# Two stacked cross-attention layers with residuals over a batch

A Trainium2 kernel in Tile, and a series of changes to it. Each change is traced through the code, then its result is given.

For each batch the kernel keeps eight residual tiles `xt` in SBUF, transposes the context into `ct`, and runs a LayerNorm attention layer followed by an RMS-norm attention layer with rotary, length-normalised queries and keys. `pair0` handles two 64-wide heads at a time with a maximum-subtracted softmax, and `half1` handles eight 32-wide heads per call with bounded scores, accumulating values and sums of exponentials on TensorE. PSUM is split into two two-bank slots of tag `s` for scores and four one-bank slots of tag `bank` for everything else. ScalarE evaluates the exponentials, VectorE and GpSimd do most of the elementwise work, and DMAs run on the `nc.sync` and `nc.scalar` queues. All semaphores are generated from the recorded tile accesses, and a slot passes to a new tile only after every access to its earlier tile.

## The inputs

The reference program's inputs, by name, type and shape:

~~~text
x: float32 [4, 1024, 512]
ctx_768: float32 [4, 1024, 384]
L0_xattn_Wq: float32 [512, 1024]
L0_xattn_Wk: float32 [384, 1024]
L0_xattn_Wv: float32 [384, 1024]
L0_xattn_Wo: float32 [1024, 512]
L0_xattn_bo: float32 [512]
L0_xattn_gamma: float32 [512]
L0_xattn_beta: float32 [512]
L1_xattn_norm_w: float32 [512]
L1_xattn_wq: float32 [512, 512]
L1_xattn_wkv: float32 [384, 1024]
L1_xattn_wout: float32 [512, 512]
~~~

## The kernel

This version passes the check below.

~~~python
from contextlib import ExitStack
import numpy as np
import concourse.bass as bass
import concourse.tile as tile
from concourse import mybir
from concourse._compat import with_exitstack
from concourse.masks import make_identity
F32 = mybir.dt.float32
AF = mybir.ActivationFunctionType
ALU = mybir.AluOpType
AX = mybir.AxisListType
P = 128
S = 1024
NT = S // P
DQ = 512
NQ = DQ // P
DC = 384
NC_ = DC // P
H = 16
HD0 = 64
INNER = H * HD0
NPAIR = INNER // P
HD1 = 32
NGRP = DQ // P
EPS = 1e-5
EPS_L2 = 1e-12
@with_exitstack
def xattn_kernel(ctx: ExitStack, tc: tile.TileContext, a: dict, out: bass.AP):
    nc = tc.nc
    x, c = a["x"], a["ctx_768"]
    B = x.shape[0]
    const = ctx.enter_context(tc.tile_pool(name="const", bufs=1))
    wts = ctx.enter_context(tc.tile_pool(name="wts", bufs=1))
    sb = ctx.enter_context(tc.tile_pool(name="sb", bufs=2))
    ps_s = ctx.enter_context(tc.tile_pool(name="ps_s", bufs=2, space=bass.MemoryType.PSUM))
    ps_1 = ctx.enter_context(tc.tile_pool(name="ps_1", bufs=4, space=bass.MemoryType.PSUM))
    def bank(name):
        return ps_1.tile([P, 512], F32, tag="bank", name=name)
    ident = const.tile([P, P], F32, name="ident")
    make_identity(nc, ident)
    ones = const.tile([P, HD0], F32, name="ones")
    nc.gpsimd.memset(ones, 1.0)
    nhalf = const.tile([P, 16], F32, name="nhalf")
    nc.gpsimd.memset(nhalf, -0.5)
    cols = const.tile([P, 3, NQ], F32, name="cols")
    for i, n in enumerate(("gamma", "beta", "norm_w")):
        nc.scalar.dma_start(cols[:, i, :], a[n])
    bo = const.tile([P, DQ], F32, name="bo")
    nc.scalar.dma_start(bo, a["bo"].partition_broadcast(P))
    cos = const.tile([P, NT, HD1], F32, name="cos")
    nc.scalar.dma_start(cos, a["cos"])
    sin = const.tile([P, NT, HD1], F32, name="sin")
    nc.scalar.dma_start(sin, a["sin"])
    wkv = wts.tile([P, NC_, 2 * DQ], F32, name="wkv")
    wq1 = wts.tile([P, NQ, DQ], F32, name="wq1")
    wo0 = wts.tile([P, NPAIR, DQ], F32, name="wo0")
    wo1 = wts.tile([P, NGRP, DQ], F32, name="wo1")
    def load_resident():
        nc.scalar.dma_start(wo0, a["Wo"].rearrange("(n p) m -> p n m", p=P))
        nc.scalar.dma_start(wkv, a["wkv"].rearrange("(n p) m -> p n m", p=P))
        nc.scalar.dma_start(wq1, a["wq"].rearrange("(n p) m -> p n m", p=P))
        nc.scalar.dma_start(wo1, a["wout"].rearrange("(n p) m -> p n m", p=P))
    def rsqrt(o, v):
        nc.gpsimd.tensor_tensor(o, v, nhalf[:, : v.shape[1]], ALU.pow)
    def project_T(dst, w, src, nk, name):
        for h in range(2):
            pp = bank(f"{name}_{h}")
            for k in range(nk):
                nc.tensor.matmul(pp, w[:, k, :], src[h][:, k, :], start=k == 0, stop=k == nk - 1)
            nc.any.tensor_copy(dst[:, h * 512 : (h + 1) * 512], pp)
    def add_projection(xt, lhs, w, t, n, name):
        pp = bank(name)
        for i in range(n):
            nc.tensor.matmul(pp, lhs[i][:, t * P : (t + 1) * P], w[:, i, :], start=i == 0, stop=i == n - 1)
        nc.vector.tensor_add(xt, xt, pp)
    def load_batch(b):
        xt = []
        ct = []
        for h in range(2):
            for t in range(4 * h, 4 * h + 4):
                xt.append(sb.tile([P, DQ], F32, tag="x", bufs=8, name=f"x_{b}_{t}"))
                nc.sync.dma_start(xt[t], x[b, t * P : (t + 1) * P, :])
            raw = sb.tile([P, 4, DC], F32, tag="wide", bufs=3, name=f"c_{b}_{h}")
            nc.sync.dma_start(raw, c[b, h * 512 : (h + 1) * 512, :].rearrange("(t p) d -> p t d", p=P))
            cT = sb.tile([P, NC_, 512], F32, tag="ctxT", bufs=2, name=f"cT_{b}_{h}")
            for k in range(NC_):
                pp = bank(f"ptc_{b}_{h}_{k}")
                for t in range(4):
                    nc.tensor.transpose(pp[:, t * P : (t + 1) * P], raw[:, t, k * P : (k + 1) * P], ident)
                nc.any.tensor_copy(cT[:, k, :], pp)
            ct.append(cT)
        return xt, ct
    def norm_T(xt, b, layer):
        res = []
        for h in range(2):
            xh = sb.tile([P, 4, DQ], F32, tag="wide", bufs=3, name=f"xh{layer}_{b}_{h}")
            rs = sb.tile([P, 4], F32, tag="rs", bufs=2, name=f"rs{layer}_{b}_{h}")
            if layer == 0:
                mv = sb.tile([P, 4, 2], F32, tag="mv", bufs=2, name=f"mv_{b}_{h}")
                for t in range(4):
                    st = sb.tile([P, 6], F32, tag="st", bufs=2, name=f"st_{b}_{h}_{t}")
                    nc.vector.bn_stats(st, xt[4 * h + t])
                    nc.vector.bn_aggr(mv[:, t, :], st)
                ve = sb.tile([P, 4], F32, tag="ve", bufs=2, name=f"ve_{b}_{h}")
                nc.gpsimd.tensor_scalar(ve, mv[:, :, 1], 1.0, EPS, ALU.mult, ALU.add)
                rsqrt(rs, ve)
                for t in range(4):
                    nc.vector.tensor_scalar(
                        xh[:, t, :], xt[4 * h + t], mv[:, t, 0:1], rs[:, t : t + 1], ALU.subtract, ALU.mult
                    )
                    nc.gpsimd.tensor_add(xt[4 * h + t], xt[4 * h + t], bo)
            else:
                ss = sb.tile([P, 4], F32, tag="ve", bufs=2, name=f"ss_{b}_{h}")
                for t in range(4):
                    nc.scalar.activation(xh[:, t, :], xt[4 * h + t], AF.Square, accum_out=ss[:, t : t + 1])
                ms = sb.tile([P, 4], F32, tag="ms", bufs=2, name=f"ms_{b}_{h}")
                nc.gpsimd.tensor_scalar(ms, ss, 1.0 / DQ, EPS, ALU.mult, ALU.add)
                rsqrt(rs, ms)
                for t in range(4):
                    nc.vector.tensor_scalar_mul(xh[:, t, :], xt[4 * h + t], rs[:, t : t + 1])
            hT = sb.tile([P, NQ, 512], F32, tag="hT", bufs=2, name=f"hT{layer}_{b}_{h}")
            for k in range(NQ):
                pp = bank(f"pth{layer}_{b}_{h}_{k}")
                for t in range(4):
                    nc.tensor.transpose(pp[:, t * P : (t + 1) * P], xh[:, t, k * P : (k + 1) * P], ident)
                if layer == 0:
                    nc.scalar.activation(
                        hT[:, k, :], pp, AF.Identity, bias=cols[:, 1, k : k + 1], scale=cols[:, 0, k : k + 1]
                    )
                else:
                    nc.vector.tensor_scalar_mul(hT[:, k, :], pp, cols[:, 2, k : k + 1])
            res.append(hT)
        return res
    def load_pair_weights(b, p):
        w = sb.tile([P, NQ + 2 * NC_, P], F32, tag="wpair", bufs=2, name=f"w_{b}_{p}")
        f = slice(p * P, (p + 1) * P)
        nc.sync.dma_start(w[:, :NQ, :], a["Wq"][:, f].rearrange("(n p) m -> p n m", p=P))
        nc.sync.dma_start(w[:, NQ : NQ + NC_, :], a["Wk"][:, f].rearrange("(n p) m -> p n m", p=P))
        nc.sync.dma_start(w[:, NQ + NC_ :, :], a["Wv"][:, f].rearrange("(n p) m -> p n m", p=P))
        return w
    QB = 256
    def pair0(b, p, hT, ct):
        w = load_pair_weights(b, p)
        n = f"{b}_{p}"
        kT = sb.tile([P, S], F32, tag="qk", bufs=5, name=f"kT0_{n}")
        project_T(kT, w[:, NQ : NQ + NC_, :], ct, NC_, f"pk0_{n}")
        v = sb.tile([P, NT, P], F32, tag="v", bufs=2, name=f"v0_{n}")
        for h in range(2):
            pp = bank(f"pv0_{n}_{h}")
            for t in range(4):
                for k in range(NC_):
                    nc.tensor.matmul(
                        pp[:, t * P : (t + 1) * P],
                        ct[h][:, k, t * P : (t + 1) * P],
                        w[:, NQ + NC_ + k, :],
                        start=k == 0,
                        stop=k == NC_ - 1,
                    )
            nc.any.tensor_copy(v[:, 4 * h : 4 * h + 4, :].rearrange("p t f -> p (t f)"), pp)
        qT = sb.tile([P, S], F32, tag="qk", bufs=5, name=f"qT0_{n}")
        project_T(qT, w[:, :NQ, :], hT, NQ, f"pq0_{n}")
        vals = sb.tile([P, S], F32, tag="vals", bufs=5, name=f"vals0_{n}")
        for qb in range(S // QB):
            eT = [sb.tile([P, NT, QB], F32, tag="wide", bufs=3, name=f"eT_{n}_{qb}_{j}") for j in range(2)]
            rT = bank(f"rT_{n}_{qb}")
            for i in range(QB // P):
                q0 = qb * QB + i * P
                rb = sb.tile([P, P], F32, tag="rb", bufs=2, name=f"rb_{n}_{qb}_{i}")
                sc = []
                for j in range(2):
                    sc.append(ps_s.tile([P, S], F32, tag="s", name=f"s0_{n}_{qb}_{i}_{j}"))
                r = [slice(j * HD0, (j + 1) * HD0) for j in range(2)]
                for kb in range(2):
                    for j in range(2):
                        nc.tensor.matmul(
                            sc[j][:, kb * 512 : (kb + 1) * 512],
                            qT[r[j], q0 : q0 + P],
                            kT[r[j], kb * 512 : (kb + 1) * 512],
                            start=True,
                            stop=True,
                        )
                for j in range(2):
                    m = sb.tile([P, 1], F32, tag="m", bufs=4, name=f"m_{n}_{qb}_{i}_{j}")
                    nc.vector.tensor_reduce(m, sc[j], AX.X, ALU.max, negate=True)
                    e = sb.tile([P, S], F32, tag="e", bufs=3, name=f"e0_{n}_{qb}_{i}_{j}")
                    l = sb.tile([P, 1], F32, tag="l", bufs=4, name=f"l_{n}_{qb}_{i}_{j}")
                    nc.scalar.activation(e, sc[j], AF.Exp, bias=m, accum_out=l)
                    li = sb.tile([P, 1], F32, tag="li", bufs=4, name=f"li_{n}_{qb}_{i}_{j}")
                    nc.vector.reciprocal(li, l)
                    nc.gpsimd.tensor_scalar(rb[:, r[j]], ones, li, HD0**-0.5, ALU.mult, ALU.mult)
                    for g in range(2):
                        pp = bank(f"pe_{n}_{qb}_{i}_{j}_{g}")
                        for k in range(4):
                            nc.tensor.transpose(
                                pp[:, k * P : (k + 1) * P], e[:, (4 * g + k) * P : (4 * g + k + 1) * P], ident
                            )
                        to = eT[j][:, 4 * g : 4 * g + 4, i * P : (i + 1) * P]
                        of = pp.rearrange("p (k q) -> p k q", q=P)
                        if g == 0:
                            nc.vector.tensor_copy(to, of)
                        else:
                            nc.scalar.copy(to, of)
                nc.tensor.transpose(rT[:, i * P : (i + 1) * P], rb, ident)
            rs = sb.tile([P, QB], F32, tag="rTs", bufs=2, name=f"rTs_{n}_{qb}")
            nc.scalar.copy(rs, rT[:, :QB])
            av = bank(f"av_{n}_{qb}")
            for k in range(NT):
                for j in range(2):
                    nc.tensor.matmul(av[r[j], :QB], v[:, k, r[j]], eT[j][:, k, :], start=k == 0, stop=k == NT - 1)
            nc.vector.tensor_mul(vals[:, qb * QB : (qb + 1) * QB], av[:, :QB], rs)
        return vals
    TH = 2
    FH = DQ // 2
    def rotated_T(dst, src, nk, w, half, name):
        for t0 in range(0, NT, TH):
            pp = bank(f"{name}_p{t0}")
            for i in range(TH):
                t = t0 + i
                for k in range(nk):
                    nc.tensor.matmul(
                        pp[:, i * FH : (i + 1) * FH],
                        src[t // 4][:, k, (t % 4) * P : (t % 4 + 1) * P],
                        w[:, k, half * FH : (half + 1) * FH],
                        start=k == 0,
                        stop=k == nk - 1,
                    )
            hd = HD1 // 2
            def heads(ap):
                return ap.rearrange("p (t h d) -> p t h d", t=TH, d=HD1)
            def spread(ap):
                return ap.unsqueeze(2).to_broadcast([P, TH, FH // HD1, ap.shape[2]])
            c_, s_ = cos[:, t0 : t0 + TH, :], sin[:, t0 : t0 + TH, :]
            t1 = sb.tile([P, TH * FH], F32, tag="t1", bufs=2, name=f"{name}_a{t0}")
            t2 = sb.tile([P, TH * FH], F32, tag="t2", bufs=2, name=f"{name}_b{t0}")
            nc.vector.tensor_mul(heads(t1), heads(pp), spread(c_))
            nc.vector.tensor_mul(heads(t2)[:, :, :, :hd], heads(pp)[:, :, :, hd:], spread(s_[:, :, :hd]))
            nc.vector.tensor_mul(heads(t2)[:, :, :, hd:], heads(pp)[:, :, :, :hd], spread(s_[:, :, hd:]))
            nc.gpsimd.tensor_add(t1, t1, t2)
            nc.gpsimd.tensor_mul(t2, t1, t1)
            nh = TH * FH // HD1
            ss = sb.tile([P, nh], F32, tag="ss", bufs=2, name=f"{name}_s{t0}")
            nc.vector.tensor_reduce(ss, t2.rearrange("p (h d) -> p h d", d=HD1), AX.X, ALU.add)
            sm = sb.tile([P, nh], F32, tag="sm", bufs=2, name=f"{name}_m{t0}")
            nc.gpsimd.tensor_scalar_max(sm, ss, EPS_L2 * EPS_L2)
            ri = sb.tile([P, nh], F32, tag="ri", bufs=2, name=f"{name}_r{t0}")
            rsqrt(ri, sm)
            nc.gpsimd.tensor_mul(
                t2.rearrange("p (h d) -> p h d", d=HD1),
                t1.rearrange("p (h d) -> p h d", d=HD1),
                ri.unsqueeze(2).to_broadcast([P, nh, HD1]),
            )
            pt = bank(f"{name}_t{t0}")
            for g in range(2):
                for i in range(TH):
                    nc.tensor.transpose(
                        pt[:, (g * TH + i) * P : (g * TH + i + 1) * P],
                        t2[:, i * FH + g * P : i * FH + (g + 1) * P],
                        ident,
                    )
            for g in range(2):
                nc.any.tensor_copy(dst[g][:, t0 * P : (t0 + TH) * P], pt[:, g * TH * P : (g + 1) * TH * P])
    def half1(b, half, ct, xnT):
        n = f"{b}_{half}"
        kT = [sb.tile([P, S], F32, tag="qk", bufs=5, name=f"kT1_{n}_{g}") for g in range(2)]
        rotated_T(kT, ct, NC_, wkv, half, f"k1_{n}")
        v = [sb.tile([P, NT, 4, 2, HD1], F32, tag="v", bufs=2, name=f"v1_{n}_{g}") for g in range(2)]
        for g in range(2):
            nc.gpsimd.memset(v[g][:, :, :, 1, :], 1.0)
        for t0 in range(0, NT, TH):
            pp = bank(f"pv1_{n}_{t0}")
            for i in range(TH):
                t = t0 + i
                for k in range(NC_):
                    nc.tensor.matmul(
                        pp[:, i * FH : (i + 1) * FH],
                        ct[t // 4][:, k, (t % 4) * P : (t % 4 + 1) * P],
                        wkv[:, k, DQ + half * FH : DQ + (half + 1) * FH],
                        start=k == 0,
                        stop=k == NC_ - 1,
                    )
            for g in range(2):
                nc.any.tensor_copy(
                    v[g][:, t0 : t0 + TH, :, 0, :],
                    pp.rearrange("p (t g h d) -> p g t h d", t=TH, g=2, d=HD1)[:, g],
                )
        qT = [sb.tile([P, S], F32, tag="qk", bufs=5, name=f"qT1_{n}_{g}") for g in range(2)]
        rotated_T(qT, xnT, NQ, wq1, half, f"q1_{n}")
        res = []
        for g in range(2):
            o = sb.tile([P, S], F32, tag="vals", bufs=5, name=f"o1_{n}_{g}")
            for qb in range(2):
                q = slice(qb * 512, (qb + 1) * 512)
                av = [bank(f"av1_{n}_{g}_{qb}_{u}") for u in range(2)]
                for k in range(NT):
                    es = []
                    sc = [ps_s.tile([P, 2, 512], F32, tag="s", name=f"s1_{n}_{g}_{qb}_{k}_{u}") for u in range(2)]
                    for j in range(4):
                        r = slice(j * HD1, (j + 1) * HD1)
                        nc.tensor.matmul(
                            sc[j // 2][:, j % 2, :],
                            kT[g][r, k * P : (k + 1) * P],
                            qT[g][r, q],
                            start=True,
                            stop=True,
                        )
                    for u in range(2):
                        e = sb.tile([P, 2, 512], F32, tag="e", bufs=3, name=f"e1_{n}_{g}_{qb}_{k}_{u}")
                        nc.scalar.activation(e, sc[u], AF.Exp, scale=float(np.sqrt(np.float32(HD1))))
                        es.append(e)
                    for j in range(4):
                        u, r = j // 2, slice(j % 2 * 2 * HD1, (j % 2 + 1) * 2 * HD1)
                        nc.tensor.matmul(
                            av[u][r, :],
                            v[g][:, k, j].rearrange("p c d -> p (c d)"),
                            es[u][:, j % 2, :],
                            start=k == 0,
                            stop=k == NT - 1,
                        )
                for j in range(4):
                    u, r0 = j // 2, j % 2 * 2 * HD1
                    rc = sb.tile([P, 512], F32, tag="t1", bufs=2, name=f"rc_{n}_{g}_{qb}_{j}")
                    nc.vector.reciprocal(rc[r0 : r0 + HD1], av[u][r0 + HD1 : r0 + 2 * HD1, :])
                    nc.vector.tensor_mul(o[j * HD1 : (j + 1) * HD1, q], av[u][r0 : r0 + HD1, :], rc[r0 : r0 + HD1])
            res.append(o)
        return res
    for b in range(B):
        xt, ct = load_batch(b)
        hT = norm_T(xt, b, 0)
        for h in range(2):
            vals = [pair0(b, p, hT, ct) for p in range(4 * h, 4 * h + 4)]
            if b == 0 and h == 0:
                load_resident()
            for t in range(NT):
                add_projection(xt[t], vals, wo0[:, 4 * h : 4 * h + 4, :], t, 4, f"po0_{b}_{h}_{t}")
        xnT = norm_T(xt, b, 1)
        o = half1(b, 0, ct, xnT) + half1(b, 1, ct, xnT)
        for t in range(NT):
            add_projection(xt[t], o, wo1, t, NGRP, f"po1_{b}_{t}")
            nc.sync.dma_start(out[b, t * P : (t + 1) * P, :], xt[t])
def _rope_tables():
    inv_freq = 1.0 / 10000.0 ** (np.arange(0, HD1, 2, dtype=np.float32) / HD1)
    freqs = np.einsum("i,j->ij", np.arange(S, dtype=np.float32), inv_freq)
    emb = np.concatenate([freqs, freqs], axis=-1)
    cos, sin = np.cos(emb).astype(np.float32), np.sin(emb).astype(np.float32)
    sin[:, : HD1 // 2] *= -1
    return [np.ascontiguousarray(v.reshape(NT, P, HD1).transpose(1, 0, 2)) for v in (cos, sin)]
def kernel(**inputs):
    import concourse.bacc as bacc
    from concourse.bass_utils import run_bass_kernel_spmd as run
    def by_feature(v):
        return np.ascontiguousarray(np.asarray(v).reshape(NQ, P).T)
    L0, L1 = "L0_xattn_", "L1_xattn_"
    given = {n: np.ascontiguousarray(inputs[n]) for n in ("x", "ctx_768")}
    given |= {n: np.ascontiguousarray(inputs[L0 + n]) for n in ("Wq", "Wk", "Wv", "Wo", "bo")}
    given |= {n: by_feature(inputs[L0 + n]) for n in ("gamma", "beta")}
    given |= {n: np.ascontiguousarray(inputs[L1 + n]) for n in ("wq", "wkv", "wout")}
    given["norm_w"] = by_feature(inputs[L1 + "norm_w"])
    given["cos"], given["sin"] = _rope_tables()
    nc = bacc.Bacc("TRN2", target_bir_lowering=False, num_devices=1)
    arrays = {f"in_{n}_dram": v for n, v in given.items()}
    aps = {n: nc.dram_tensor(f"in_{n}_dram", v.shape, F32, kind="ExternalInput").ap() for n, v in given.items()}
    out = nc.dram_tensor("out_0_dram", given["x"].shape, F32, kind="ExternalOutput").ap()
    with tile.TileContext(nc) as tc:
        xattn_kernel(tc, aps, out)
    r = run(nc, [arrays], core_ids=[0])
    return r.results[0]["out_0_dram"]
~~~

## The check

Each version is built for the chip and then run in the instruction-level simulator with its race detector on. The run must end, and the outputs must be finite and agree with the reference within bounds. A version can fail by a data race (a PSUM bank conflict among them), a semaphore race, a deadlock, NaN or inf, wrong values, a read of memory that it has not written, or a refusal by the build. The simulator fills memory that was never written with NaN and refuses most reads of bytes that still belong to an earlier tile. Tile gives a tile its slot at its first write; tiles of one tag take their slots in the order in which the code first writes them, while other ready work may be reordered; a deadlock over slots is found when the kernel is built.

## Change 1, to the kernel above

~~~diff
--- before.py
+++ after.py
@@ -78,7 +78,7 @@
         ct = []
         for h in range(2):
             for t in range(4 * h, 4 * h + 4):
-                xt.append(sb.tile([P, DQ], F32, tag="x", bufs=8, name=f"x_{b}_{t}"))
+                xt.append(sb.tile([P, DQ], F32, tag="x", bufs=9, name=f"x_{b}_{t}"))
                 nc.sync.dma_start(xt[t], x[b, t * P : (t + 1) * P, :])
             raw = sb.tile([P, 4, DC], F32, tag="wide", bufs=3, name=f"c_{b}_{h}")
             nc.sync.dma_start(raw, c[b, h * 512 : (h + 1) * 512, :].rearrange("(t p) d -> p t d", p=P))
@@ -144,7 +144,7 @@
         n = f"{b}_{p}"
         kT = sb.tile([P, S], F32, tag="qk", bufs=5, name=f"kT0_{n}")
         project_T(kT, w[:, NQ : NQ + NC_, :], ct, NC_, f"pk0_{n}")
-        v = sb.tile([P, NT, P], F32, tag="v", bufs=2, name=f"v0_{n}")
+        v = sb.tile([P, NT, P], F32, tag="v", bufs=3, name=f"v0_{n}")
         for h in range(2):
             pp = bank(f"pv0_{n}_{h}")
             for t in range(4):
@@ -263,9 +263,7 @@
         n = f"{b}_{half}"
         kT = [sb.tile([P, S], F32, tag="qk", bufs=5, name=f"kT1_{n}_{g}") for g in range(2)]
         rotated_T(kT, ct, NC_, wkv, half, f"k1_{n}")
-        v = [sb.tile([P, NT, 4, 2, HD1], F32, tag="v", bufs=2, name=f"v1_{n}_{g}") for g in range(2)]
-        for g in range(2):
-            nc.gpsimd.memset(v[g][:, :, :, 1, :], 1.0)
+        v = [sb.tile([P, NT, P], F32, tag="v", bufs=3, name=f"v1_{n}_{g}") for g in range(2)]
         for t0 in range(0, NT, TH):
             pp = bank(f"pv1_{n}_{t0}")
             for i in range(TH):
@@ -280,8 +278,7 @@
                     )
             for g in range(2):
                 nc.any.tensor_copy(
-                    v[g][:, t0 : t0 + TH, :, 0, :],
-                    pp.rearrange("p (t g h d) -> p g t h d", t=TH, g=2, d=HD1)[:, g],
+                    v[g][:, t0 : t0 + TH, :], pp.rearrange("p (t g f) -> p g t f", t=TH, g=2)[:, g]
                 )
         qT = [sb.tile([P, S], F32, tag="qk", bufs=5, name=f"qT1_{n}_{g}") for g in range(2)]
         rotated_T(qT, xnT, NQ, wq1, half, f"q1_{n}")
@@ -290,7 +287,8 @@
             o = sb.tile([P, S], F32, tag="vals", bufs=5, name=f"o1_{n}_{g}")
             for qb in range(2):
                 q = slice(qb * 512, (qb + 1) * 512)
-                av = [bank(f"av1_{n}_{g}_{qb}_{u}") for u in range(2)]
+                av = bank(f"av1_{n}_{g}_{qb}")
+                su = bank(f"su1_{n}_{g}_{qb}")
                 for k in range(NT):
                     es = []
                     sc = [ps_s.tile([P, 2, 512], F32, tag="s", name=f"s1_{n}_{g}_{qb}_{k}_{u}") for u in range(2)]
@@ -302,25 +300,27 @@
                             qT[g][r, q],
                             start=True,
                             stop=True,
+                            tile_position=(j * HD1, 0),
                         )
                     for u in range(2):
                         e = sb.tile([P, 2, 512], F32, tag="e", bufs=3, name=f"e1_{n}_{g}_{qb}_{k}_{u}")
                         nc.scalar.activation(e, sc[u], AF.Exp, scale=float(np.sqrt(np.float32(HD1))))
                         es.append(e)
                     for j in range(4):
-                        u, r = j // 2, slice(j % 2 * 2 * HD1, (j % 2 + 1) * 2 * HD1)
+                        r = slice(j * HD1, (j + 1) * HD1)
                         nc.tensor.matmul(
-                            av[u][r, :],
-                            v[g][:, k, j].rearrange("p c d -> p (c d)"),
-                            es[u][:, j % 2, :],
-                            start=k == 0,
-                            stop=k == NT - 1,
+                            av[r, :], v[g][:, k, r], es[j // 2][:, j % 2, :],
+                            start=k == 0, stop=k == NT - 1, tile_position=(0, j * HD1),
                         )
-                for j in range(4):
-                    u, r0 = j // 2, j % 2 * 2 * HD1
-                    rc = sb.tile([P, 512], F32, tag="t1", bufs=2, name=f"rc_{n}_{g}_{qb}_{j}")
-                    nc.vector.reciprocal(rc[r0 : r0 + HD1], av[u][r0 + HD1 : r0 + 2 * HD1, :])
-                    nc.vector.tensor_mul(o[j * HD1 : (j + 1) * HD1, q], av[u][r0 : r0 + HD1, :], rc[r0 : r0 + HD1])
+                    for j in range(4):
+                        r = slice(j * HD1, (j + 1) * HD1)
+                        nc.tensor.matmul(
+                            su[r, :], ones[:, :HD1], es[j // 2][:, j % 2, :],
+                            start=k == 0, stop=k == NT - 1, tile_position=(0, j * HD1),
+                        )
+                rc = sb.tile([P, 512], F32, tag="rc", bufs=1, name=f"rc_{n}_{g}_{qb}")
+                nc.vector.reciprocal(rc, su)
+                nc.vector.tensor_mul(o[:, q], av, rc)
             res.append(o)
         return res
     for b in range(B):
~~~

The change stores plain value columns in `v`, sums the exponentials into a separate bank `su` with `ones`, passes explicit `tile_position` values, changes the slots of `x` and `v`, and gives `rc` a tag of its own. Two things are to be checked: whether all SBUF pools fit one partition together, and whether every matmul into `av` and `su` accumulates only in the quadrant its `tile_position` names.

`const` takes 4,992 bytes per partition and `wts` 45,056, together 48.875 KiB. In `sb`, `x` takes 9 × 2 = 18 KiB, `v` takes 3 × 4 = 12 KiB, since `[P, NT, P]` is 4 KiB in both functions, and the new `rc` takes 2 KiB. With the other tags `sb` is 158.0625 KiB, so the sum is 206.9375 KiB. The usable 224 − 16 = 208 KiB holds it, and both `tag="v"` lines give `bufs=3`.

Head `j` writes `av[r, :]` and `su[r, :]` on partitions 32j to 32j+31, and `tile_position=(0, j * HD1)` names the same column start. The stationary operands `v[g][:, k, r]` and `ones[:, :HD1]` have 128 rows and 32 columns, so each output is one quadrant of one bank. The Trainium skill, page "PSUM — Partial Sum Buffer", says that a first matmul clears written-bits only in the quadrants it writes. `start=k == 0` therefore leaves the other three heads' bits alone, and each quadrant sums its own eight `k` steps. The closing `tensor_mul` has one PSUM input, `av`.

Verdict: it passes the check.

Result: the version passed the check.

## Change 2, on top of change 1

~~~diff
--- before.py
+++ after.py
@@ -78,7 +78,7 @@
         ct = []
         for h in range(2):
             for t in range(4 * h, 4 * h + 4):
-                xt.append(sb.tile([P, DQ], F32, tag="x", bufs=9, name=f"x_{b}_{t}"))
+                xt.append(sb.tile([P, DQ], F32, tag="x", bufs=8, name=f"x_{b}_{t}"))
                 nc.sync.dma_start(xt[t], x[b, t * P : (t + 1) * P, :])
             raw = sb.tile([P, 4, DC], F32, tag="wide", bufs=3, name=f"c_{b}_{h}")
             nc.sync.dma_start(raw, c[b, h * 512 : (h + 1) * 512, :].rearrange("(t p) d -> p t d", p=P))
~~~

The change lowers the slot count of tag `x` in `load_batch` from nine to eight. Two things are to be checked: whether each `x` load of a later batch waits until the `out` DMA has read the tile that held its slot, and whether no instruction needed for that release waits behind the load on the `nc.sync` queue.

`load_batch` writes eight tiles of tag `x` per batch, and all eight stay live until the closing loop over `t`, so eight slots hold exactly one batch. The last accesses to `xt[t]` are the `tensor_add` of the `wo1` projection and then `nc.sync.dma_start(out[b, t * P : (t + 1) * P, :], xt[t])`. A slot's release depends on every accessor, that store included. The first write of a later batch's tile needs a released slot, so the load waits on the store's completion and not merely on its place in the queue. No load overwrites bytes still being read.

The stores of batch `b` precede the next `load_batch` in the code, and a load without a free slot is not ready, so it cannot be moved ahead of the store that frees it. A load may stand between two stores, but it waits on one in front of it. The stores of batch `b` need `o`, `wo1` and `xt[t]` of that batch, and nothing that a later load brings. Waits run from the later batch to the earlier one, and no circle closes.

Verdict: it passes the check.

Result: the version passed the check.

## Change 3, to the kernel above

~~~diff
--- before.py
+++ after.py
@@ -78,7 +78,7 @@
         ct = []
         for h in range(2):
             for t in range(4 * h, 4 * h + 4):
-                xt.append(sb.tile([P, DQ], F32, tag="x", bufs=8, name=f"x_{b}_{t}"))
+                xt.append(sb.tile([P, DQ], F32, tag="x", bufs=9, name=f"x_{b}_{t}"))
                 nc.sync.dma_start(xt[t], x[b, t * P : (t + 1) * P, :])
             raw = sb.tile([P, 4, DC], F32, tag="wide", bufs=3, name=f"c_{b}_{h}")
             nc.sync.dma_start(raw, c[b, h * 512 : (h + 1) * 512, :].rearrange("(t p) d -> p t d", p=P))
~~~

The change raises the slot count of tag `x` in `load_batch` from eight to nine. Two things are to be checked: whether the pools `const`, `wts` and `sb` still fit one SBUF partition together with the additional slot, and whether an `x` tile of a later batch takes a slot only after the last access to its earlier tile.

`const` holds 512 + 256 + 64 + 64 + 2,048 + 1,024 + 1,024 = 4,992 bytes per partition, with `cols` padded to 64. `wts` holds 12,288 + 8,192 + 16,384 + 8,192 = 45,056. Together they are 48.875 KiB.

In `sb`, in KiB: `x` 9 × 2 = 18, `wide` 24, `ctxT` 12, `hT` 16, `wpair` 10, `qk` 20, `v` 16, `vals` 20, `e` 12, `t1` 4, `t2` 4, `rTs` 2, `rb` 1. The slot of `v` is 8 KiB because `half1` asks for `[P, NT, 4, 2, HD1]`. Eleven small tags add 1,088 bytes, which makes 160.0625 KiB. The Trainium skill, page "SBUF — State Buffer", gives 224 KiB per partition less 16 KiB of descriptor scratch, so 208. The three pools need 208.9375 KiB, and `sb`, opened after the other two, does not fit.

The reuse of `x` slots is in order: a release depends on the `out` store, the last reader of `xt[t]`. That does not help, because the pool cannot be placed and the build refuses the kernel.

Verdict: the build refuses it.

Result: the version was refused by the build.

~~~text
ValueError: Not enough space for pool "sb" with 160.0625 kb per partition, max_allocated=0 in MemoryType.SB. There was 158.96875 kb per partition left
  Pool allocated at kernel.py:34
  line 364, in kernel: xattn_kernel(tc, aps, out)
~~~
